# A change to a kernel

A Trainium2 kernel in raw Bass. Each change is traced through the code before it is run; then its result is given, and at the end why.

## The inputs

From the reference program:

~~~python
kernel_name = 'mk_recurrent_d1_jaxref_r8_b58ba0'
_drawn_inputs = setup_inputs
def setup_inputs(seed: int=0):
    np.random.seed(seed)
    _w = jnp.asarray
    def _L0_attn_setup():
        import jax, jax.numpy as jnp
        import numpy as np
        EMBED_DIM = 256
        NUM_HEADS = 32
        HEAD_DIM = EMBED_DIM // NUM_HEADS
        BATCH = 2
        SEQ_LEN = 256
        key = jax.random.key(seed)
        ks = jax.random.split(key, 5)
        scale = 1.0 / np.sqrt(EMBED_DIM)
        x = jax.random.normal(ks[0], (BATCH, SEQ_LEN, EMBED_DIM), dtype=jnp.float32)
        Wq = jax.random.normal(ks[1], (EMBED_DIM, EMBED_DIM), dtype=jnp.float32) * scale
        Wk = jax.random.normal(ks[2], (EMBED_DIM, EMBED_DIM), dtype=jnp.float32) * scale
        Wv = jax.random.normal(ks[3], (EMBED_DIM, EMBED_DIM), dtype=jnp.float32) * scale
        Wo = jax.random.normal(ks[4], (EMBED_DIM, EMBED_DIM), dtype=jnp.float32) * scale
        return {'x': x, 'Wq': Wq, 'Wk': Wk, 'Wv': Wv, 'Wo': Wo}
    _L0_attn_in = _L0_attn_setup()
    def _L0_ffn_setup():
        import jax, jax.numpy as jnp
        import numpy as np
        N_GROUP = 8
        TOPK_GROUP = 3
        TOP_K = 6
        ROUTED_SCALE = 1.0
        key = jax.random.key(seed)
        ks = jax.random.split(key, 8)
        B, S, H, I, E = (2, 256, 256, 128, 32)
        SI = 2 * I
        s = 0.02
        return {'hidden_states': jax.random.normal(ks[0], (B, S, H), jnp.float32), 'gate_weight': jax.random.normal(ks[1], (E, H), jnp.float32) * s, 'w1': jax.random.normal(ks[2], (E, I, H), jnp.float32) * s, 'w2': jax.random.normal(ks[3], (E, H, I), jnp.float32) * s, 'w3': jax.random.normal(ks[4], (E, I, H), jnp.float32) * s, 'sw1': jax.random.normal(ks[5], (SI, H), jnp.float32) * s, 'sw2': jax.random.normal(ks[6], (H, SI), jnp.float32) * s, 'sw3': jax.random.normal(ks[7], (SI, H), jnp.float32) * s}
    _L0_ffn_in = _L0_ffn_setup()
    _d = {'L0_attn_x': _L0_attn_in['x'], 'L0_attn_Wq': _L0_attn_in['Wq'], 'L0_attn_Wk': _L0_attn_in['Wk'], 'L0_attn_Wv': _L0_attn_in['Wv'], 'L0_attn_Wo': _L0_attn_in['Wo'], 'L0_ffn_gate_weight': _L0_ffn_in['gate_weight'], 'L0_ffn_w1': _L0_ffn_in['w1'], 'L0_ffn_w2': _L0_ffn_in['w2'], 'L0_ffn_w3': _L0_ffn_in['w3'], 'L0_ffn_sw1': _L0_ffn_in['sw1'], 'L0_ffn_sw2': _L0_ffn_in['sw2'], 'L0_ffn_sw3': _L0_ffn_in['sw3']}
    _x0 = _d['L0_attn_x']
    _d['L0_attn_x'] = jax.random.normal(jax.random.fold_in(jax.random.key(seed), 1), (8, 512, 256), dtype=_x0.dtype)
    del _x0
    return _d
def setup_inputs(seed=0):
    import zlib
    import numpy as np
    out = dict(_drawn_inputs(seed))
    spreads = {}
    factors = {'L0_attn_Wq': 7.196,
     'L0_attn_Wk': 7.267,
     'L0_attn_Wv': 7.167,
     'L0_attn_Wo': 7.189,
     'L0_ffn_gate_weight': 8.0,
     'L0_ffn_w1': 8.0,
     'L0_ffn_w2': 8.0,
     'L0_ffn_w3': 8.0,
     'L0_ffn_sw1': 7.606,
     'L0_ffn_sw2': 7.551,
     'L0_ffn_sw3': 7.53}
    for name, (base, spread) in spreads.items():
        noise = np.random.default_rng([zlib.crc32(name.encode()), seed]).standard_normal(out[name].shape)
        drawn = base * np.exp(spread * noise) if base else spread * noise
        out[name] = jnp.asarray(drawn.astype(out[name].dtype))
    for name, factor in factors.items():
        out[name] = (out[name] * factor).astype(out[name].dtype)
    return out
~~~

## The kernel

This version passes the check below. Parts that the changes do not touch are left out, as marked.

~~~python
from contextlib import ExitStack
import numpy as np
import concourse.bass as bass
from concourse import mybir
ALU = mybir.AluOpType
ACT = mybir.ActivationFunctionType
F32 = mybir.dt.float32
BF16 = mybir.dt.bfloat16
F16 = mybir.dt.float16
I32 = mybir.dt.int32
AX_X = mybir.AxisListType.X
P = 128
B, S, H = 8, 512, 256
T = B * S
TILES = T // P
TB = S // P
HC = H // P
E, I, SI = 32, 128, 256
GROUPS, TOP_GROUPS, TOP_K = 8, 3, 6
PER_GROUP = E // GROUPS
# ... lines 21 to 32 stand in the diff
X_UP, W_UP = 256.0, 64.0
PARTS = ((0, 0), (0, 1), (1, 0))
SLOT_RING = 8
ACCS = 2
class Item:
    def __init__(self, base, c, unroll):
        self.base, self.c, self.unroll = base, c, unroll
        self.n = base + c
        self.static = isinstance(base, int)
        self.slot = c % unroll
    def rounds(self, each, back=0):
        return self.base * (each // self.unroll) + each * ((self.c - back) // self.unroll)
    def behind(self, k):
        return not self.static or self.n >= k
def settle(eng, waited, item):
    if not item.static:
        eng.sem_inc(waited, 1)
def rolled(eng, total, unroll, peel, body):
    for c in range(peel):
        body(Item(0, c, unroll))
    if peel < total:
        with eng.Fori(peel // unroll, total // unroll) as r:
            for c in range(unroll):
                body(Item(r * unroll, c, unroll))
def registers(nc, engine, table, at, n, most):
# ... lines 58 to 64 stand in the diff
        for stage, lead in stages:
            if isinstance(base, int) and not 0 <= c + lead < total:
                continue
            item = Item(base, c + lead, unroll)
            if numbers:
                item.number = loaded[c + lead - least] if loaded else lambda n=item.n: numbers(n, 1)[0]
            stage(item)
    loop_to = (total - most) // unroll * unroll
    for s in range(-most, loop_from):
        step(0, s)
    with eng.Fori(loop_from // unroll, loop_to // unroll) as r:
        loaded = [lambda v=v: v for v in numbers(r * unroll + least, unroll + most - least)] if numbers else None
        for c in range(unroll):
            step(r * unroll, c, loaded)
    for s in range(loop_to, total - least):
        step(0, s)
def gated_attention_moe(nc, x, wq, wk, wvT, wo, gwT, wexp, sw13T, sw2T, out):
    with ExitStack() as ctx:
        def sb(name, shape, dt=F32):
            return ctx.enter_context(nc.sbuf_tensor(name, shape, dt))
        def sem(name):
            return ctx.enter_context(nc.semaphore(name))
# ... lines 87 to 90 left out
        acc_d = [nc.dram_tensor(f"acc{k}_d", [T + P, H], F32).ap() for k in range(ACCS)]
# ... lines 92 to 95 left out
        s_all = sb("s_all", [P, TILES * H])
# ... lines 97 to 102 left out
        def chunks(v, c=HC):
            return v.rearrange("p (c n) -> p c n", c=c)
        disp, xn, xnT = zip(*[(chunks(carve(TB * ROW), TB), chunks(carve(TB * H), TB), chunks(carve(HC * S)))
                              for _ in range(2)])
        raw_last = early[:, 0:EB * WEXP]
# ... lines 108 to 111 left out
        pad = sb("pad", [P, ROW])
        ident = sb("ident", [P, P])
        tri = sb("tri", [P, P], BF16)
        ones = sb("ones", [P, P], BF16)
        work = sb("work", [P, 9 * 512 + 2 * 1024])
        def part(at, n, c=None):
            return chunks(work[:, at:at + n], c) if c else work[:, at:at + n]
        g_s, a_s, p_s, r_s, m_s = (part(512 * k, 512, HC) for k in range(5))
        silu_s = [part(2560 + 512 * k, 512) for k in range(2)]
        hT_s = part(3584, 1024, HC)
# ... lines 122 to 132 stand in the diff
        gs, ggt, geq, gpref, gsel = (carve(gfull) for _ in range(5))
        expd = shifted
        cnt_et, inc_et, pos, wts = gt, eq, pref, scores
        sel16 = sb("sel16", [P, full], BF16)
        restart = sb("restart", [P, full])
# ... lines 138 to 153 left out
        w_off, w_col, w_row = tables
# ... lines 155 to 157 left out
        def last(k):
            return w_all[:, k * TB * H:(k + 1) * TB * H]
        accs_l = [[last((ACCS + 2) * k + n) for k in range(LAST_RING)] for n in range(ACCS)]
        g_l, o_l = ([last((ACCS + 2) * k + ACCS + n) for k in range(LAST_RING)] for n in range(2))
        ps = ctx.enter_context(nc.psum_tensor("ps", [P, 8, 512], F32))
        s_waited_dve, s_waited_pool, s_waited_sp = (sem(f"s_waited_{e}") for e in ("dve", "pool", "sp"))
        s_const = sem("s_const")
        s_w = sem("s_w")
        s_gw = sem("s_gw")
        s_wexp = sem("s_wexp")
        s_whi = sem("s_whi")
        s_wlo = sem("s_wlo")
        s_x = sems("s_x", B)
        s_stats = sem("s_stats")
        s_ln = sem("s_ln")
        s_var = sem("s_var")
# ... lines 174 to 183 left out
        s_sel = sem("s_sel")
        s_cnt = sem("s_cnt")
        s_pos = sem("s_pos")
# ... lines 187 to 192 left out
        s_g_ps, s_a_ps, s_s_ps, s_r_ps, s_m_ps = (sem(f"s_{n}_ps") for n in "gasrm")
        s_g, s_a, s_p, s_r, s_m = (sem(f"s_{n}") for n in "gaprm")
        s_ab_ps = sem("s_ab_ps")
        s_silu = sem("s_silu")
# ... lines 197 to 199 left out
        s_at_ps = sem("s_at_ps")
        s_at = sem("s_at")
# ... lines 202 to 206 left out
        s_zero = sem("s_zero")
# ... lines 208 to 211 left out
        s_add = sems("s_add", SLOT_RING)
# ... lines 213 to 215 left out
        s_out = sems("s_out", LAST_RING)
        def weights_of(b, low):
            return w16[:, bass.ds(b.n * (EB * 2 * WEXP), EB * 2 * WEXP)].rearrange(
                "p (e c) -> p e c", e=EB)[:, :, low * WEXP:(low + 1) * WEXP]
        def raw_weights(b, last):
            v = raw_last if last else w_all[:, bass.ds((b.n + 1) * (EB * WEXP), EB * WEXP)]
            return v.rearrange("p (e c) -> p e c", e=EB)
        block = ctx.enter_context(nc.Block())
        ENG = mybir.EngineType
        @block.sync
        def _(sp):
            for b in range(B):
                sp.dma_start(s_all[:, b * TB * H:(b + 1) * TB * H].rearrange("p (t c) -> p t c", c=H),
                             x_b[b]).then_inc(s_x[b], 16)
            def rows(b):
                sp.wait_ge(s_xn, b.n * TB + TB)
                settle(sp, s_waited_sp, b)
                if b.behind(2):
                    sp.wait_ge(s_disp[b.slot], b.rounds(16 * TB * TOP_K))
                sp.dma_start(disp[b.slot][:, :, 0:H], xn[b.slot]).then_inc(s_rows[b.slot], 16)
            rolled(sp, B, 2, 2, rows)
            sp.wait_ge(s_disp[0], 16 * TOP_K * TILES // 2)
            sp.wait_ge(s_at, 2 * (B - 1))
            sp.dma_start(raw_last, wexp[:, (B - 1) * EB * WEXP:]).then_inc(s_wexp, 16)
            sp.wait_ge(s_table, 1)
            with nc.allow_non_contiguous_dma(reason="three small tables"):
                for k in range(3):
                    sp.dma_start(table_d[k].rearrange("(c p) -> p c", p=P), table[:, k, :]).then_inc(s_table_d, 16)
            sp.wait_ge(s_table_d, 48)
            for k in range(3):
                sp.dma_start(tables[k][:, 1:1 + 2 * P], table_d[k:k + 1, :]).then_inc(s_tables, 16)
            sp.wait_ge(s_tables, 48)
            for k in range(2):
                sp.wait_ge(s_disp[k], 16 * TOP_K * TILES // 2)
            sp.wait_ge(s_pads, 32)
            sp.wait_ge(s_at, 2 * B)
            for k in range(2):
                sp.wait_ge(s_acc0[k], 16 * (B // 2))
            def load_slots(t, row):
                if t.behind(SLOT_RING):
                    sp.wait_ge(s_add[t.slot], t.rounds(16))
                sp.dma_start(slot[:, t.slot, :], slots_d[bass.ds(row, P), :]).then_inc(s_slot[t.slot], 16)
            def round_of_slots(base):
                for c, row in enumerate(registers(nc, ENG.SP, w_row, base, SLOT_RING, SLOTS - P)):
                    load_slots(Item(base, c, SLOT_RING), row)
            round_of_slots(0)
            sp.wait_ge(s_wlo, B)
            sp.dma_start(x_last.rearrange("p (b t c) -> p b t c", t=TB, c=H),
                         x.rearrange("(b t p) c -> p b t c", t=TB, p=P)).then_inc(s_xl, 16)
            with sp.Fori(1, SLOT_TILES // SLOT_RING) as r:
                round_of_slots(r * SLOT_RING)
            for k in range(SLOT_RING):
                sp.wait_ge(s_add[k], 16 * (SLOT_TILES // SLOT_RING))
            def load_last(b):
                for dst, src in zip(accs_l, acc_b):
                    sp.dma_start(dst[b.slot].rearrange("p (t c) -> p t c", c=H), src[b.n]).then_inc(s_fin[b.slot], 16)
            def store_out(b):
                sp.wait_ge(s_o, b.n + 1)
                sp.dma_start(out_b[b.n], o_l[b.slot].rearrange("p (t c) -> p t c", c=H)).then_inc(s_out[b.slot], 16)
            for c in range(LAST_RING):
                load_last(Item(0, c, LAST_RING))
            for c in range(B - LAST_RING):
                sp.wait_ge(s_gate, c + 1)
# ... lines 279 to 282 left out
            for k in range(LAST_RING):
                sp.wait_ge(s_out[k], 16 * (B // LAST_RING))
        @block.gpsimd
        def _(pool):
            pool.memset(ident[:], 0.0).then_inc(s_const, 1)
            pool.memset(pad[:], 0.0).then_inc(s_const, 1)
            pool.memset(tri[:], 1.0).then_inc(s_const, 1)
# ... lines 290 to 298 left out
            pool.affine_select(out=ident[:], in_=ident[:], compare_op=ALU.not_equal, fill=1.0,
                               base=0, pattern=[[-1, P]], channel_multiplier=1).then_inc(s_const, 1)
            pool.iota(pad[:, C_TOKEN:C_TOKEN + 1].bitcast(I32), pattern=[[0, 1]], base=T, channel_multiplier=1).then_inc(s_const, 1)
            pool.affine_select(out=tri[:], in_=tri[:], compare_op=ALU.is_gt, fill=0.0,
                               base=0, pattern=[[1, P]], channel_multiplier=-1).then_inc(s_const, 1)
            for r, n in ((restart, E), (restart4, TB), (restart8, GROUPS)):
                pool.memset(r[:].rearrange("p (t e) -> p t e", e=n)[:, :, 0:1], 0.0).then_inc(s_const, 1)
            def scatter_rows(b):
                pool.wait_ge(s_rows[b.slot], b.rounds(16) + 16)
                pool.wait_ge(s_extra, b.n + 1)
                settle(pool, s_waited_pool, b)
                for t in range(TB):
                    for k in range(TOP_K):
                        at = disp[b.slot][:, t, C_SLOT + k:C_SLOT + k + 1].bitcast(I32)
                        pool.indirect_dma_start(slots_d[:, :], bass.IndirectOffsetOnAxis(ap=at, axis=0),
                                                disp[b.slot][:, t, :], None, bounds_check=SLOTS - 1,
                                                oob_is_err=False).then_inc(s_disp[b.slot], 16)
            rolled(pool, B, 2, 0, scatter_rows)
            pool.wait_ge(s_zero, 16 * ACCS)
            def add_rows(t):
                if t.behind(ACCS):
                    pool.wait_ge(s_add[(t.slot - ACCS) % SLOT_RING], t.rounds(16, back=ACCS) + 16)
                pool.wait_ge(s_ey, t.n + 1)
# ... lines 322 to 328 stand in the diff
                pool.wait_ge(s_gate, b.n + 1)
                pool.tensor_tensor(g_l[b.slot], g_l[b.slot], s_all[:, bass.ds(b.n * (TB * H), TB * H)],
                                   ALU.mult).then_inc(s_sg, 1)
            rolled(pool, B, LAST_RING, 0, gate)
        @block.scalar
        def _(act):
# ... lines 335 to 338 left out
            def root(b):
                act.wait_ge(s_var, b.n + 1)
                act.activation(std[:], var[:], ACT.Sqrt).then_inc(s_std, 1)
            def turned(b):
                for n in range(2):
# ... lines 344 to 370 stand in the diff
                    act.wait_ge(s_y_ps, b.n * 2 + n + 1)
                    act.activation(y_s[b.slot][:, 2 * n:2 * n + 2, :],
                                   ps[:, 6 + n, :].rearrange("p (t c) -> p t c", c=H), ACT.Copy).then_inc(s_y, 1)
                act.wait_ge(s_r_ps, b.n + 1)
# ... lines 375 to 404 stand in the diff
                    act.wait_ge(s_eab_ps, t.n - 1)
                act.wait_ge(s_eT_ps, t.n + 1)
                act.activation(xT[t.slot % 2][:, 0], chunks(ps[:, t.slot % 2, 0:H]), ACT.Copy, scale=X_UP).then_inc(s_eThi, 1)
            def silu(t):
                if t.behind(2):
                    act.wait_ge(s_eh, t.n - 1)
                act.wait_ge(s_eab_ps, t.n + 1)
                act.activation(silu_e[t.slot % 2], ps[:, 2 + t.slot % 2, 0:I], ACT.Silu,
                               scale=1.0 / (X_UP * W_UP)).then_inc(s_esilu, 1)
            def turned_hidden(t):
                act.wait_ge(s_ehT_ps, t.n + 1)
                if t.behind(2):
                    act.wait_ge(s_ey_ps, t.n - 1)
# ... lines 418 to 427 stand in the diff
            def gate(b):
                act.wait_ge(s_sum, b.n * (ACCS - 1) + ACCS - 1)
                if b.behind(LAST_RING):
                    act.wait_ge(s_o, b.n - LAST_RING + 1)
                act.activation(g_l[b.slot], accs_l[0][b.slot], ACT.Silu).then_inc(s_gate, 1)
            rolled(act, B, LAST_RING, LAST_RING, gate)
        @block.tensor
        def _(pe):
            pe.wait_ge(s_const, 18)
            pe.wait_ge(s_gw, 16)
# ... lines 438 to 445 stand in the diff
                                              xn[b.slot][:, 2 * n + t, c * P:(c + 1) * P], ident[:])
                    mm.then_inc(s_xt_ps, 1)
                if b.behind(1):
                    pe.wait_ge(s_h, b.n * HC - 1)
                for t in range(TB):
                    if t % 2 == 0:
                        pe.wait_ge(s_xt, b.n * 2 + t // 2 + 1)
                    for c in range(HC):
# ... lines 454 to 459 stand in the diff
                        mm = pe.matmul(ps[:, bank, m * H:(m + 1) * H], lhs[:, k, m * P:(m + 1) * P], rhs[:, k, :],
                                       start=(k == 0), stop=(k == HC - 1))
                mm.then_inc(done, 1)
            def shared_up(b, m):
# ... lines 464 to 467 left out
                mm.then_inc(s_ab_ps, 1)
            def by_tile(b, bank, lhs, rhs, done):
                for n in range(2):
                    for t in range(2):
                        for k in range(HC):
                            at = (2 * n + t) * P
# ... lines 474 to 476 left out
            def batch(b, more=True):
                xb = xn[b.slot]
                if b.behind(1):
                    pe.wait_ge(s_m, b.n)
                for m in range(HC):
                    for t in range(TB):
                        mm = pe.matmul(ps[:, 0, m * H:(m + 1) * H], xb[:, t, m * P:(m + 1) * P], xb[:, t, :],
# ... lines 484 to 499 stand in the diff
                pe.wait_ge(s_a, b.n + 1)
                product(0, w_q, a_s, s_s_ps)
                if more:
                    turn(Item(b.base, b.c + 1, 2))
                pe.wait_ge(s_h, b.n * HC + HC)
                by_tile(b, 6, hT_s, sw2, s_y_ps)
                pe.wait_ge(s_p, b.n * HC + HC)
# ... lines 507 to 519 stand in the diff
            with pe.Fori(1, (B - 2) // 2) as r:
                for c in range(2):
                    batch(Item(r * 2, c, 2))
            batch(Item(0, B - 2, 2))
            batch(Item(0, B - 1, 2), more=False)
            pe.wait_ge(s_tables, 48)
            pe.wait_ge(s_wlo, B)
            pe.wait_ge(s_at, 2 * B)
            pe.wait_ge(s_y, 2 * B)
            def turn_rows(t):
                pe.wait_ge(s_slot[t.slot], t.rounds(16) + 16)
# ... lines 531 to 563 left out
        def _(dve):
            LN_STEPS = 8
            LINKS = 36
            def normal(b, var_done=None):
                base = b.n * LN_STEPS
                xb = s_all[:, bass.ds(b.n * (TB * H), TB * H)]
                for t in range(TB):
                    dve.bn_stats(stats[:, t, :], s_all[:, bass.ds(b.n * (TB * H) + t * H, H)]).then_inc(s_stats, 1)
                dve.wait_ge(s_stats, b.n * TB + TB)
                settle(dve, s_waited_dve, b)
                for t in range(TB):
                    ins = dve.bn_aggr(mv[:, t, :], stats[:, t, :])
                ins.then_inc(s_ln, 1)
                dve.wait_ge(s_ln, base + 1)
                dve.tensor_scalar(var[:], mv[:, :, 1], EPS, None, ALU.add).then_inc(s_var, 1)
            def normal_end(b):
                base = b.n * LN_STEPS
                dve.wait_ge(s_std, b.n + 1)
                dve.reciprocal(rough[:], std[:]).then_inc(s_ln, 1)
                dve.wait_ge(s_ln, base + 2)
                dve.tensor_tensor(newt[:], rough[:], rough[:], ALU.mult).then_inc(s_ln, 1)
                dve.wait_ge(s_ln, base + 3)
                dve.tensor_tensor(newt[:], newt[:], var[:], ALU.mult).then_inc(s_ln, 1)
                dve.wait_ge(s_ln, base + 4)
                dve.tensor_scalar(newt[:], newt[:], -0.5, 1.5, ALU.mult, ALU.add).then_inc(s_ln, 1)
                dve.wait_ge(s_ln, base + 5)
                dve.tensor_tensor(rstd[:], rough[:], newt[:], ALU.mult).then_inc(s_ln, 3)
                dve.wait_ge(s_ln, base + LN_STEPS)
                if b.behind(2):
                    dve.wait_ge(s_rows[b.slot], b.rounds(16))
                    dve.wait_ge(s_g_ps, b.n - 1)
                for t in range(TB):
                    dve.tensor_scalar(xn[b.slot][:, t, :], s_all[:, bass.ds(b.n * (TB * H) + t * H, H)],
                                      mv[:, t, 0:1], rstd[:, t:t + 1], ALU.subtract, ALU.mult).then_inc(s_xn, 1)
            links = {"n": 0, "b": None}
            def then(ins):
                links["n"] += 1
                ins.then_inc(s_chain, 1)
                dve.wait_ge(s_chain, links["b"].n * LINKS + links["n"])
            def by(v, n):
                return v.rearrange("p (t e) -> p t e", e=n)
            def spread(v, n):
                return v.unsqueeze(2).to_broadcast([P, v.shape[1], n])
            def choose(vals, n, k, above, same, prefix, chosen, again):
                settle(dve, s_waited_dve, links["b"])
                for t in range(TB):
                    ins = dve.max(top8[:, t, :], vals[:, t * n:(t + 1) * n])
# ... lines 611 to 619 left out
            def route(b):
                links["n"], links["b"] = 0, b
                dve.wait_ge(s_lg, b.n + 1)
                then(dve.tensor_reduce(row1[:], by(logits, E), AX_X, ALU.max))
                dve.tensor_tensor(by(shifted, E), by(logits, E), spread(row1[:], E), ALU.subtract).then_inc(s_shift, 1)
                dve.wait_ge(s_exp, b.n + 1)
                then(dve.tensor_reduce(row2[:], by(expd, E), AX_X, ALU.add))
                then(dve.reciprocal(row3[:], row2[:]))
                then(dve.tensor_tensor(by(scores, E), by(expd, E), spread(row3[:], E), ALU.mult))
                then(dve.tensor_reduce(gs, scores.rearrange("p (n g) -> p n g", g=PER_GROUP), AX_X, ALU.max))
                choose(gs, GROUPS, TOP_GROUPS, ggt, geq, gpref, gsel, restart8[:])
                then(dve.tensor_tensor(masked.rearrange("p (n g) -> p n g", g=PER_GROUP),
                                       scores.rearrange("p (n g) -> p n g", g=PER_GROUP),
                                       gsel.unsqueeze(2).to_broadcast([P, gfull, PER_GROUP]), ALU.mult))
                choose(masked, E, TOP_K, gt, eq, pref, sel, restart[:])
                dve.tensor_copy(sel16[:], sel).then_inc(s_sel, 1)
# ... lines 636 to 647 stand in the diff
                then(dve.tensor_tensor(pos, pos, sel, ALU.mult))
                settle(dve, s_waited_dve, b)
                for t in range(TB):
                    ins = dve.max(top8[:, t, :], pos[:, t * E:(t + 1) * E])
                then(ins)
                if b.behind(2):
                    dve.wait_ge(s_disp[b.slot], b.rounds(16 * TB * TOP_K))
# ... lines 655 to 662 left out
                ins = dve.tensor_tensor(d[:, :, C_WEIGHT:C_WEIGHT + E], by(wts, E), spread(row3[:], E), ALU.mult)
                ins.then_inc(s_extra, 1)
# ... lines 665 to 667 left out
            def hidden(b, m):
                dve.wait_ge(s_silu, b.n * HC + m + 1)
                dve.tensor_tensor(hT_s[:, m, :], silu_s[m], ps[:, 5 + 2 * m, :], ALU.mult).then_inc(s_h, 1)
            def low_weights(b, last):
                dve.wait_ge(s_whi, b.n + 1)
# ... lines 673 to 685 stand in the diff
                dve.wait_ge(s_mx, b.n + 1)
                dve.tensor_scalar(nmx[:], mx[:], -SCALE, None, ALU.mult).then_inc(s_nmx, 1)
                dve.wait_ge(s_ex, b.n * HC + HC)
                dve.reciprocal(rinv[:], rsum[:]).then_inc(s_ri, 1)
# ... lines 690 to 706 stand in the diff
                then(dve.tensor_tensor(used[:], first[:], used[:], ALU.subtract))
                then(dve.tensor_scalar(padded_i[:], used[:], float(P - 1), None, ALU.add))
                then(dve.tensor_scalar(padded_i[:], padded_i[:], -P, None, ALU.bitwise_and))
                then(dve.tensor_copy(padded[:], padded_i[:]))
                then(dve.tensor_tensor_scan(ends[:], padded[:], padded[:], 0.0, ALU.add, ALU.bypass))
                then(dve.scalar_tensor_tensor(shift[:], first[:], -1.0, ends[:], ALU.add, ALU.subtract))
                then(dve.tensor_scalar(ends[:], ends[:], 1.0 / P, None, ALU.mult))
                dve.memset(jump[:, E - 1:E], float(SLOTS))
                then(dve.tensor_tensor(jump[:, 0:E - 1], shift[:, 1:E], shift[:, 0:E - 1], ALU.subtract))
                for c in range(2):
                    ins = dve.tensor_scalar(pairs[:, c, :], ends[:], tile_f[:, c:c + 1], None, ALU.is_le)
                then(ins)
                dve.tensor_reduce(expert[:], pairs[:], AX_X, ALU.add)
                then(dve.tensor_tensor(jumps[:], pairs[:], jump[:].unsqueeze(1).to_broadcast([P, 2, E]), ALU.mult))
                then(dve.tensor_reduce(begin[:], jumps[:], AX_X, ALU.add))
                then(dve.scalar_tensor_tensor(begin[:], tile_f[:], float(P), begin[:], ALU.mult, ALU.add))
                then(dve.tensor_scalar(begin[:], begin[:], shift[:, 0:1], None, ALU.add))
                then(dve.tensor_scalar(expert[:], expert[:], float(E - 1), None, ALU.min))
# ... lines 725 to 740 stand in the diff
                for c in range(2):
# ... lines 742 to 748 stand in the diff
                                         ALU.mult, ALU.subtract).then_inc(s_eT, 1)
            def hidden_rows(t):
                dve.wait_ge(s_esilu, t.n + 1)
                if t.behind(2):
                    dve.wait_ge(s_ehT_ps, t.n - 1)
                dve.scalar_tensor_tensor(h_e[t.slot % 2], ps[:, 2 + t.slot % 2, I:2 * I], 1.0 / (X_UP * W_UP),
                                         silu_e[t.slot % 2], ALU.mult, ALU.mult).then_inc(s_eh, 1)
# ... lines 756 to 761 left out
            def sum_y(b):
                dve.wait_ge(s_fin[b.slot], b.rounds(16 * ACCS) + 16 * ACCS)
                a = [v[b.slot] for v in accs_l]
                for k in range(1, ACCS):
                    dve.tensor_tensor(a[0], a[0], a[k], ALU.add).then_inc(s_sum, 1)
                    if k < ACCS - 1:
                        dve.wait_ge(s_sum, b.n * (ACCS - 1) + k)
# ... lines 769 to 804 left out
~~~

## The check

Each version is built for the chip and then run in the instruction-level simulator with its race detector on. The run must end, and the outputs must be finite and agree with the reference within bounds. A version can fail by a data race, a semaphore race, a deadlock, NaN or inf, wrong values, a read of memory that it has not written, or a refusal by the build. The simulator fills memory that was never written with NaN and refuses most reads of bytes that still belong to an earlier tile. The race detector takes semaphore waits and drains, with what follows from them, as order. Queue order serves between TensorE's matmuls and transposes, except in the row-tile case below; on another engine it does not order a compute instruction's write after an earlier compute instruction's read, whatever the distance. It also counts as data races, when nothing orders them, two engines on one PSUM bank and 32-partition quadrant, reads included; two matmuls from different row tiles of one tiling mode into one bank and quadrant; and two Pool instructions in which different Q7 cores both read or both write the same 16 partitions, the cores being counted from each operand's start partition. A wait on an engine's compute instruction covers its earlier compute instructions. Most reads of SBUF or PSUM bytes last written under another tensor's name are refused, padding included.

## Change 1, to the kernel above

~~~diff
--- before.py
+++ after.py
@@ -21,12 +21,20 @@
 HEAD_DIM = 8
 SCALE = 1.0 / float(np.sqrt(HEAD_DIM))
 EPS = 1e-5
-SLOT_TILES = T * TOP_K // P + E
 REGION = P + T
 SLOTS = E * REGION + P
 EXTRA = 48
 ROW = H + EXTRA
 C_WEIGHT, C_TOKEN, C_SLOT = H, H + E, H + E + 1
+LAST_RING = 4
+WEXP = HC * 2 * I + H
+EB = E // B
+X_UP, W_UP = 256.0, 64.0
+PARTS = ((0, 0), (0, 1), (1, 0))
+SLOT_RING = 12
+OUT_RING = 6
+ACCS = 3
+SLOT_TILES = -(-(T * TOP_K // P + E) // SLOT_RING) * SLOT_RING
 LAST_RING = 4
 WEXP = HC * 2 * I + H
 EB = E // B
@@ -58,7 +66,7 @@
     return nc.values_load_multi_w_load_instructions(
         table[0:1, bass.ds(at + 1, n)], engines=[engine], min_val=0, max_val=most,
         skip_runtime_bounds_check_because="the tables' entries are bounded where they are computed")[1]
-def skewed(eng, total, stages, numbers=None, loop_from=2 * SLOT_RING, unroll=SLOT_RING):
+def skewed(eng, total, stages, numbers=None, loop_from=SLOT_RING, unroll=SLOT_RING):
     most = max(lead for _, lead in stages)
     least = min(lead for _, lead in stages)
     def step(base, c, loaded=None):
@@ -122,11 +130,15 @@
         y_s = [part(4608 + 1024 * k, 1024, TB) for k in range(2)]
         mx, nmx, rsum, rinv = (sb(n, [P, HC]) for n in ("mx", "nmx", "rsum", "rinv"))
         slot = part(0, SLOT_RING * ROW, SLOT_RING)
-        xT = [part(2432 + 256 * k, 256).bitcast(F16).rearrange("p (s c n) -> p s c n", s=2, c=HC) for k in range(2)]
-        silu_e = [part(2944 + 128 * k, 128) for k in range(2)]
-        h_e = [part(3200 + 128 * k, 128) for k in range(2)]
-        hT_e = [chunks(part(3456 + 128 * k, 128).bitcast(F16), 2) for k in range(2)]
-        y_e = part(3712, SLOT_RING * H, SLOT_RING)
+        at = SLOT_RING * ROW
+        xT = [part(at + H * k, H).bitcast(F16).rearrange("p (s c n) -> p s c n", s=2, c=HC) for k in range(2)]
+        at += 2 * H
+        silu_e, h_e = ([part(at + (2 * n + k) * I, I) for k in range(2)] for n in range(2))
+        at += 4 * I
+        hT_e = [chunks(part(at + I * k, I).bitcast(F16), 2) for k in range(2)]
+        at += 2 * I
+        y_e = part(at, OUT_RING * H, OUT_RING)
+        assert at + OUT_RING * H <= work.shape[1]
         w16 = w_all[:].bitcast(F16)
         full, gfull = TB * E, TB * GROUPS
         logits, shifted, scores, masked, gt, eq, pref, sel = (carve(full) for _ in range(8))
@@ -322,7 +334,7 @@
                 settle(pool, s_waited_pool, t)
                 to = slot[:, t.slot, C_TOKEN:C_TOKEN + 1].bitcast(I32)
                 pool.indirect_dma_start(acc_d[t.slot % ACCS][:, :], bass.IndirectOffsetOnAxis(ap=to, axis=0),
-                                        y_e[:, t.slot, :], None, bounds_check=T + P - 1, oob_is_err=False,
+                                        y_e[:, t.slot % OUT_RING, :], None, bounds_check=T + P - 1, oob_is_err=False,
                                         compute_op=ALU.add).then_inc(s_add[t.slot], 16)
             rolled(pool, SLOT_TILES, SLOT_RING, SLOT_RING, add_rows)
             def gate(b):
@@ -344,27 +356,40 @@
                     act.wait_ge(s_xt_ps, b.n * 2 + n + 1)
                     act.activation(xnT[b.slot][:, :, 2 * n * P:(2 * n + 2) * P].rearrange("p c (t n) -> p t c n", t=2),
                                    ps[:, 2 + n, :].rearrange("p (t c n) -> p t c n", t=2, c=HC), ACT.Copy).then_inc(s_xt, 1)
+            def gate_scores(b):
                 act.wait_ge(s_lg_ps, b.n + 1)
                 if b.behind(1):
                     act.wait_ge(s_shift, b.n)
                 act.activation(logits, ps[:, 4, 0:full], ACT.Copy).then_inc(s_lg, 1)
-            def batch(b, last=False, normal=True):
                 act.wait_ge(s_shift, b.n + 1)
                 act.activation(expd, shifted, ACT.Exp).then_inc(s_exp, 1)
+            def high_weights(b, last):
+                act.wait_ge(s_wexp, b.n * 16 + 16)
+                if b.behind(1):
+                    act.wait_ge(s_wlo, b.n)
+                act.activation(weights_of(b, 0), raw_weights(b, last), ACT.Copy, scale=W_UP).then_inc(s_whi, 1)
+            def batch(b, normal=True, last=False):
                 if not last:
                     act.dma_start(w_all[:, bass.ds((b.n + 1) * (EB * WEXP), EB * WEXP)],
                                   wexp[:, bass.ds(b.n * (EB * WEXP), EB * WEXP)]).then_inc(s_wexp, 16)
                 act.wait_ge(s_g_ps, b.n + 1)
                 act.activation(g_s, chunks(ps[:, 0, :]), ACT.Copy).then_inc(s_g, 1)
-                for m in range(HC):
-                    act.wait_ge(s_ab_ps, b.n * HC + m + 1)
-                    act.activation(silu_s[m], ps[:, 4 + 2 * m, :], ACT.Silu).then_inc(s_silu, 1)
+                act.wait_ge(s_ab_ps, b.n * HC + 1)
+                act.activation(silu_s[0], ps[:, 4, :], ACT.Silu).then_inc(s_silu, 1)
+                act.wait_ge(s_a_ps, b.n + 1)
+                act.activation(a_s, chunks(ps[:, 1, :]), ACT.Copy).then_inc(s_a, 1)
+                act.wait_ge(s_ab_ps, b.n * HC + 2)
+                act.activation(silu_s[1], ps[:, 6, :], ACT.Silu).then_inc(s_silu, 1)
                 if not last:
                     turned(Item(b.base, b.c + 1, 2))
                 act.wait_ge(s_nmx, b.n + 1)
                 for c in range(HC):
                     act.activation(p_s[:, c, :], ps[:, 0, c * H:(c + 1) * H], ACT.Exp, bias=nmx[:, c:c + 1],
                                    scale=SCALE, accum_out=rsum[:, c:c + 1]).then_inc(s_ex, 1)
+                if last:
+                    high_weights(b, last)
+                else:
+                    gate_scores(Item(b.base, b.c + 1, 2))
                 for n in range(2):
                     if n == 0 and b.behind(2):
                         act.wait_ge(s_acc0[b.slot], b.rounds(16))
@@ -375,30 +400,37 @@
                 act.activation(r_s, chunks(ps[:, 1, :]), ACT.Copy).then_inc(s_r, 1)
                 act.wait_ge(s_y, b.n * 2 + 2)
                 act.dma_start(acc_b[0][b.n], y_s[b.slot]).then_inc(s_acc0[b.slot], 16)
+                act.wait_ge(s_m_ps, b.n + 1)
+                act.activation(m_s, chunks(ps[:, 0, :]), ACT.Copy).then_inc(s_m, 1)
+                for n in range(2):
+                    act.wait_ge(s_at_ps, b.n * 2 + n + 1)
+                    act.activation(s_all[:, bass.ds(b.n * (TB * H) + n * 2 * H, 2 * H)], ps[:, 2 + n, :], ACT.Copy).then_inc(s_at, 1)
                 if normal:
                     root(Item(b.base, b.c + 2, 2))
-                act.wait_ge(s_wexp, b.n * 16 + 16)
-                if b.behind(1):
-                    act.wait_ge(s_wlo, b.n)
-                act.activation(weights_of(b, 0), raw_weights(b, last), ACT.Copy, scale=W_UP).then_inc(s_whi, 1)
+                if not last:
+                    high_weights(b, last)
             root(Item(0, 0, 2))
+            turned(Item(0, 0, 2))
+            gate_scores(Item(0, 0, 2))
             root(Item(0, 1, 2))
-            turned(Item(0, 0, 2))
             act.wait_ge(s_const, 18)
             act.dma_start(acc_d[0][T:, :], pad[:, 0:H]).then_inc(s_zero, 16)
             act.dma_start(slots_d[E * REGION:, :], pad[:]).then_inc(s_pads, 16)
+            def zeros(a):
+                act.dma_start(a.rearrange("(t p) c -> p t c", p=P),
+                              pad[:, 0:H].unsqueeze(1).to_broadcast([P, TILES + 1, H])).then_inc(s_zero, 16)
             batch(Item(0, 0, 2))
             act.dma_start(slots_d[0:E * REGION, :].rearrange("(e r) c -> r e c", r=REGION)[0:P],
                           pad[:].unsqueeze(1).to_broadcast([P, E, ROW])).then_inc(s_pads, 16)
             batch(Item(0, 1, 2))
-            for a in acc_d[1:]:
-                act.dma_start(a.rearrange("(t p) c -> p t c", p=P),
-                              pad[:, 0:H].unsqueeze(1).to_broadcast([P, TILES + 1, H])).then_inc(s_zero, 16)
+            zeros(acc_d[1])
             with act.Fori(1, (B - 2) // 2) as r:
                 for c in range(2):
                     batch(Item(r * 2, c, 2))
+            for a in acc_d[2:]:
+                zeros(a)
             batch(Item(0, B - 2, 2), normal=False)
-            batch(Item(0, B - 1, 2), last=True, normal=False)
+            batch(Item(0, B - 1, 2), normal=False, last=True)
             act.wait_ge(s_tables, 48)
             def high_rows(t):
                 if t.behind(2):
@@ -418,10 +450,10 @@
                 act.activation(hT_e[t.slot % 2][:, 0], ps[:, 4 + t.slot % 2, 0:P], ACT.Copy).then_inc(s_ehThi, 1)
             def weigh(t):
                 column = t.number()
-                if t.behind(SLOT_RING):
-                    act.wait_ge(s_add[t.slot], t.rounds(16))
+                if t.behind(OUT_RING):
+                    act.wait_ge(s_add[(t.slot - OUT_RING) % SLOT_RING], t.rounds(16, back=OUT_RING) + 16)
                 act.wait_ge(s_ey_ps, t.n + 1)
-                act.activation(y_e[:, t.slot, :], ps[:, 6 + t.slot % 2, 0:H], ACT.Copy,
+                act.activation(y_e[:, t.slot % OUT_RING, :], ps[:, 6 + t.slot % 2, 0:H], ACT.Copy,
                                scale=slot[:, t.slot, bass.ds(column + C_WEIGHT, 1)]).then_inc(s_ey, 1)
             skewed(act, SLOT_TILES, [(high_rows, 2), (silu, 1), (turned_hidden, 0), (weigh, -1)],
                    lambda at, n: registers(nc, ENG.Activation, w_col, at, n, E - 1))
@@ -438,8 +470,8 @@
             def turn(b):
                 for n in range(2):
                     pe.wait_ge(s_xn, b.n * TB + 2 * n + 2)
-                    if n == 1 and b.behind(1):
-                        pe.wait_ge(s_pos, b.n)
+                    if n == 0 and b.behind(2):
+                        pe.wait_ge(s_at, b.n * 2 - 2)
                     for t in range(2):
                         for c in range(HC):
                             mm = pe.transpose(ps[:, 2 + n, (t * HC + c) * P:(t * HC + c + 1) * P],
@@ -454,6 +486,10 @@
                         mm = pe.matmul(ps[:, 4, t * E:(t + 1) * E], xnT[b.slot][:, c, t * P:(t + 1) * P],
                                        g_w[:, c, :], start=(c == 0), stop=(c == HC - 1))
                 mm.then_inc(s_lg_ps, 1)
+            def count(b):
+                pe.wait_ge(s_sel, b.n + 1)
+                pe.matmul(ps[:, 5, 0:full], ones[:], sel16[:], start=True, stop=True)
+                pe.matmul(ps[:, 5, full:2 * full], tri[:], sel16[:], start=True, stop=True).then_inc(s_cnt, 1)
             def product(bank, lhs, rhs, done):
                 for m in range(HC):
                     for k in range(HC):
@@ -484,16 +520,12 @@
                                        start=(t == 0), stop=(t == TB - 1))
                 mm.then_inc(s_g_ps, 1)
                 pe.wait_ge(s_lg, b.n + 1)
+                pe.wait_ge(s_pos, b.n + 1)
                 shared_up(b, 0)
                 pe.wait_ge(s_g, b.n + 1)
                 if b.behind(1):
                     pe.wait_ge(s_r, b.n)
                 product(1, g_s, w_k, s_a_ps)
-                pe.wait_ge(s_sel, b.n + 1)
-                if b.behind(1):
-                    pe.wait_ge(s_at, b.n * 2)
-                pe.matmul(ps[:, 3, 0:full], ones[:], sel16[:], start=True, stop=True)
-                pe.matmul(ps[:, 3, full:2 * full], tri[:], sel16[:], start=True, stop=True).then_inc(s_cnt, 1)
                 if b.behind(1):
                     pe.wait_ge(s_y, b.n * 2)
                 shared_up(b, 1)
@@ -507,13 +539,16 @@
                 product(1, p_s, w_o, s_r_ps)
                 pe.wait_ge(s_r, b.n + 1)
                 product(0, w_vT, r_s, s_m_ps)
+                if more:
+                    count(Item(b.base, b.c + 1, 2))
                 pe.wait_ge(s_m, b.n + 1)
                 if more:
                     pe.wait_ge(s_xt, b.n * 2 + 4)
                 else:
-                    pe.wait_ge(s_pos, b.n + 1)
+                    pe.wait_ge(s_at, b.n * 2)
                 by_tile(b, 2, xnT[b.slot], m_s, s_at_ps)
             turn(Item(0, 0, 2))
+            count(Item(0, 0, 2))
             pe.wait_ge(s_w, 16 * 6)
             batch(Item(0, 0, 2))
             batch(Item(0, 1, 2))
@@ -636,12 +671,12 @@
             def place(b):
                 et = "p (e t) -> p e t"
                 dve.wait_ge(s_cnt, b.n + 1)
-                then(dve.tensor_copy(cnt_et.rearrange("p (e t) -> p t e", t=TB), by(ps[:, 3, 0:full], E)))
+                then(dve.tensor_copy(cnt_et.rearrange("p (e t) -> p t e", t=TB), by(ps[:, 5, 0:full], E)))
                 then(dve.tensor_tensor_scan(inc_et, restart4[:], cnt_et, 0.0, ALU.mult, ALU.add))
                 then(dve.tensor_tensor(cnt_et, inc_et, cnt_et, ALU.subtract))
                 then(dve.tensor_tensor(cnt_et.rearrange(et, t=TB), cnt_et.rearrange(et, t=TB), spread(first[:], TB), ALU.add))
                 dve.tensor_tensor(first[:], first[:], inc_et.rearrange(et, t=TB)[:, :, TB - 1], ALU.add)
-                ins = dve.tensor_tensor(by(pos, E), by(ps[:, 3, full:2 * full], E),
+                ins = dve.tensor_tensor(by(pos, E), by(ps[:, 5, full:2 * full], E),
                                         cnt_et.rearrange("p (e t) -> p t e", t=TB), ALU.add)
                 ins.then_inc(s_pos, 1)
                 dve.wait_ge(s_pos, b.n + 1)
@@ -673,13 +708,7 @@
                 dve.scalar_tensor_tensor(weights_of(b, 1), raw_weights(b, last), W_UP, weights_of(b, 0),
                                          ALU.mult, ALU.subtract).then_inc(s_wlo, 1)
             def batch(b, more=True, last=False):
-                route(b)
                 hidden(b, 0)
-                dve.wait_ge(s_a_ps, b.n + 1)
-                dve.tensor_copy(a_s, chunks(ps[:, 1, :])).then_inc(s_a, 1)
-                place(b)
-                if last:
-                    slot_tiles()
                 hidden(b, 1)
                 dve.wait_ge(s_s_ps, b.n + 1)
                 dve.tensor_reduce(mx[:], chunks(ps[:, 0, :]), AX_X, ALU.max).then_inc(s_mx, 1)
@@ -690,17 +719,15 @@
                 dve.wait_ge(s_ri, b.n + 1)
                 for c in range(HC):
                     dve.tensor_scalar(p_s[:, c, :], p_s[:, c, :], rinv[:, c:c + 1], None, ALU.mult).then_inc(s_p, 1)
+                if not last:
+                    route(Item(b.base, b.c + 1, 2))
+                    place(Item(b.base, b.c + 1, 2))
                 if more:
                     normal(Item(b.base, b.c + 2, 2))
-                dve.wait_ge(s_m_ps, b.n + 1)
-                dve.tensor_copy(m_s, chunks(ps[:, 0, :])).then_inc(s_m, 1)
-                if more:
                     normal_end(Item(b.base, b.c + 2, 2))
-                if not last:
-                    low_weights(b, False)
-                for n in range(2):
-                    dve.wait_ge(s_at_ps, b.n * 2 + n + 1)
-                    dve.tensor_copy(s_all[:, bass.ds(b.n * (TB * H) + n * 2 * H, 2 * H)], ps[:, 2 + n, :]).then_inc(s_at, 1)
+                elif not last:
+                    slot_tiles()
+                low_weights(b, last)
             def slot_tiles():
                 links["n"], links["b"] = 0, Item(0, B, 2)
                 then(dve.tensor_copy(used[:], first_i[:]))
@@ -725,16 +752,20 @@
                 dve.tensor_scalar(table[:, 0, :], expert[:], float(2 * WEXP), None, ALU.mult)
                 dve.tensor_copy(table[:, 1, :], expert[:])
                 dve.tensor_scalar(table[:, 2, :], begin[:], float(SLOTS - P), None, ALU.min).then_inc(s_table, 1)
-            for c in range(2):
-                dve.wait_ge(s_x[c], 16)
-                normal(Item(0, c, 2))
-                normal_end(Item(0, c, 2))
-            for c in range(2, B):
-                dve.wait_ge(s_x[c], 16)
+            dve.wait_ge(s_x[0], 16)
+            normal(Item(0, 0, 2))
+            normal_end(Item(0, 0, 2))
             dve.wait_ge(s_const, 18)
             dve.tensor_copy(tile_f[:], tile_i[:])
             dve.tensor_copy(token[:], token_i[:])
             dve.tensor_copy(first[:], first_i[:])
+            route(Item(0, 0, 2))
+            place(Item(0, 0, 2))
+            dve.wait_ge(s_x[1], 16)
+            normal(Item(0, 1, 2))
+            normal_end(Item(0, 1, 2))
+            for c in range(2, B):
+                dve.wait_ge(s_x[c], 16)
             batch(Item(0, 0, 2))
             batch(Item(0, 1, 2))
             with dve.Fori(1, (B - 2) // 2) as r:
@@ -742,7 +773,6 @@
                     batch(Item(r * 2, c, 2))
             batch(Item(0, B - 2, 2), more=False)
             batch(Item(0, B - 1, 2), more=False, last=True)
-            low_weights(Item(0, B - 1, 2), True)
             def low_rows(t):
                 dve.wait_ge(s_eThi, t.n + 1)
                 dve.scalar_tensor_tensor(xT[t.slot % 2][:, 1], chunks(ps[:, t.slot % 2, 0:H]), X_UP, xT[t.slot % 2][:, 0],
~~~

### Trace

1. Hunks in order.
- Constants: adds SLOT_RING = 12, OUT_RING = 6, ACCS = 3 and a rounded SLOT_TILES.
- `skewed`: loop_from becomes SLOT_RING.
- Work area: the parts after `slot` are laid out from `at`, and y_e gets OUT_RING slots.
- Pool `add_rows`: y_e index modulo OUT_RING.
- ACT: gate_scores and high_weights are split out. a_s, m_s and the s_all write-back move in from DVE. Zeroing goes through `zeros`, and `weigh` gets a new wait.
- PE: `count` goes to bank 5, `turn` waits on s_at, and waits in `batch` change.
- DVE: route/place run one batch ahead, slot_tiles moves, and the prologue is reordered.

2. Which constants hold? The first hunk adds eight net lines (12 to 20), and the next header is `-58 +66`, again an offset of eight. So nothing between those hunks is removed. The hunk's trailing context is `LAST_RING = 4`, `WEXP`, `EB`. After it the unchanged file continues with `X_UP, W_UP`, `PARTS`, `SLOT_RING = 8`, `ACCS = 2`. These old assignments run after the new block, so the final values are SLOT_RING = 8, ACCS = 2 and OUT_RING = 6. SLOT_TILES was computed while SLOT_RING was 12: 192 + 32 = 224, rounded up to 19 * 12 = 228. It stays 228.

3. Does the build still accept the layout? With 8 slots of ROW = 304, `at` = 2432. xT takes it to 2944, silu_e/h_e to 3456, hT_e to 3712, and y_e ends at 5248. `work` has 4608 + 2048 = 6656 columns, so the assert holds. The default arguments of `skewed` are evaluated after the override, giving loop_from = 8 and unroll = 8.

4. Zeroing: `acc_d` has two tensors. s_zero gets 16 from the tail of acc_d[0] and 16 from zeros(acc_d[1]), while `acc_d[2:]` is empty. Pool waits `16 * ACCS` = 32, which is met.

5. Phase one, PSUM. Bank 5 holds counts for b+1. `count` follows product r of batch b, and PE has already waited `s_h` at b*2+2, so hidden has finished with bank 5. `shared_up(b, 0)` overwrites it after `pe.wait_ge(s_pos, b.n + 1)`, which covers DVE's reads. Banks 2 and 3: turn(b') waits s_at >= 2b'-2, which is the write-back of batch b'-2, while by_tile(b'-1) is issued after turn(b') and after s_xt. For the last batch, s_at >= 14 covers batch 6. Bank 1: `s_a` precedes the overwrite by r, and `s_r` precedes the next a. Bank 0: the wait on s_m at the next G guards ACT's new read.

6. Phase one, progress. Prologue: DVE normal(0) leads to ACT root(0), turned(0) and gate_scores(0). PE then does count(0) from s_sel, and DVE place(0) proceeds. ACT root(1) follows, fed by normal(1). In a middle batch b = 3, DVE route(4) waits on ACT gate_scores(4), which comes after turned(4) and the exponentials. place(4) waits on count(4), after s_r, and ACT supplies r_s without needing place. normal_end(5) waits on root(5), which ACT reaches after m_s and the two write-backs; PE gives those after s_m and s_xt. high_weights(3) then feeds low_weights(3). No cycle appears in the printed lines.

7. Last batches. Batch 6 runs route(7), place(7), then slot_tiles, so the links base Item(0, B) still comes last. `place`'s end is partly left out, so the padding of its chain to LINKS cannot be read. high_weights(7) waits s_wlo >= 7, which low_weights(6) gives. SP loads raw_last after s_at >= 14, which ACT gives in batch 6, before it waits for s_wexp = 128. That closes.

8. Slot phase: who may overwrite y_e? Item.slot is c % 8, and both sides index `t.slot % OUT_RING`. Tiles 0 to 5 use slots 0 to 5, tile 6 uses 0, tile 7 uses 1, and tile 8 (slot 0) uses 0 again. Since 8 is not a multiple of 6, the distance back to the last user at tile 8 is 2, not 6.

9. The wait for tile 8: `act.wait_ge(s_add[(t.slot - OUT_RING) % SLOT_RING], t.rounds(16, back=OUT_RING) + 16)`. The index is (0-6)%8 = 2 and the value is 16*((8-6)//8)+16 = 16. That is tile 2's scatter. y_e[:, 0] was last handed to tile 6's scatter, which signals s_add[6].

10. Is tile 6's scatter ordered before that write in another way? add_rows(6) waits for s_add[4] and s_ey >= 7, then starts a DMA reading y_e[:, 0]. ACT's earlier high_rows(11) depends on slot 3 being reloaded, hence on s_add[3] >= 16. Among the loads, that of tile 14 is the first that would need s_add[6]. PE's skew is in left-out lines, yet reaching tile 14 before tile 8's product would need a six-tile lead over two xT buffers, whose users are guarded per two tiles. Pool's own chain runs only two back and ACT does not wait on it. So ACT's write for tile 8 and the DMA read for tile 6 are unordered. The Trainium skill's DMA page gives only the completion semaphore as proof that a DMA has ended, and s_add[6] is not awaited. Tile 9 repeats this with tile 7.

11. Counts at the end: SP's `Fori(1, SLOT_TILES // SLOT_RING)` is 228 // 8 = 28, so tiles 0 to 223 are loaded and s_slot[0] stops at 448. Pool's `rolled` likewise adds 224 tiles. ACT's `skewed` has loop_to = (228-2)//8*8 = 224, then static steps through tile 227. high_rows(224) needs s_eT_ps for a tile whose turn_rows waits `s_slot[0]` >= 16*28+16 = 464. That never comes, so the engines hang at tile 224.

12. Weighing: two faults follow from the surviving `SLOT_RING = 8`. The unordered reuse of y_e slot 0 is met at tile 8 on every schedule, since the detector goes by order rather than timing. The hang is also certain but comes 216 tiles later. The forecast is a data race on y_e, with the hang as the next candidate should the detector report only after the run.

Verdict before the run: it fails with a data race (chance of passing: 3 in 100).

### Result

The version failed with a semaphore race.

~~~text
SemaphoreRace: SP (I-95) increments semaphore 106:s_wexp from 112 to 128 and is not ordered after Activation (I-984)'s wait for it >= 112, which can be met by Activation (I-947) (incremented it to 112) and also by this update: on hardware the wait may pass after either.
~~~

## Trying a fix

SP's raw_last load raises s_wexp from 112 to 128. Activation's wait for 112 is high_weights of batch 6, counting seven loads. SP starts after s_at >= 14. The change moved the s_at write-backs to Activation, ahead of high_weights(6); before, DVE's low_weights(6) preceded them and followed s_whi. Now s_at proves nothing about that wait. SP's load can be made to follow it: waiting for s_whi >= B - 1 supplies this, since high_weights(6) raises s_whi to 7 after its wait; high_weights(7) still follows the load.

Steps 9 to 11 name two further faults, mended here: effective SLOT_RING 8 meets OUT_RING 6 and 228 tiles. Ring 12 cannot simply survive: Item.rounds computes 16 // 12 = 1. Setting 8 and 4 gives 224 tiles and matching slots.

~~~diff
--- before.py
+++ after.py
@@ -32,6 +32,6 @@
 X_UP, W_UP = 256.0, 64.0
 PARTS = ((0, 0), (0, 1), (1, 0))
-SLOT_RING = 12
-OUT_RING = 6
+SLOT_RING = 8
+OUT_RING = 4
 ACCS = 3
 SLOT_TILES = -(-(T * TOP_K // P + E) // SLOT_RING) * SLOT_RING
@@ -249,4 +249,5 @@
             sp.wait_ge(s_disp[0], 16 * TOP_K * TILES // 2)
             sp.wait_ge(s_at, 2 * (B - 1))
+            sp.wait_ge(s_whi, B - 1)
             sp.dma_start(raw_last, wexp[:, (B - 1) * EB * WEXP:]).then_inc(s_wexp, 16)
             sp.wait_ge(s_table, 1)
~~~

The s_whi wait orders SP's increment after Activation's wait and adds no cycle, because high_weights(6) needs only the first seven loads and s_wlo = 6. With 224 tiles every load has a consumer. Since 4 divides 8, weigh waits for the scatter that last read its y_e slot; y_e ends at 4736 of 6656 columns. The left-out PE and DVE slot loops under loop_from = 8 remain the main risk; a pass is likely. Chance of passing: 77 in 100.

The patched version passed the check.

The pass confirms the patch as a whole, not run on a chip: the `s_whi` wait cures the semaphore race, and no run isolates the ring edits. The load gives up its overlap with batch 6's `high_weights`, and two of the six output slots are given up, with the ring of 12, which took effect only in `SLOT_TILES`. `ACCS = 3` stays dead: the repeated constants still set 8 and 2. They remain to be mended, together with `rounds` if 12 is wanted.

## Why change 1 failed

This load was ordered after neither. Before the change, DVE's `low_weights(b, False)` ahead of its `s_at` copies gave the first order.

The Trainium skill's DMA page supports the rule: with two DMAs in flight on one semaphore, early completions of one can fill the other's count. A chip could convert stale weights.

The y_e slots have a rule too: the wait has to show that the slot's last user has finished; here it awaits that user's own semaphore. With `t.slot % OUT_RING` as the index, that needs the slot count to divide the ring.

The trace in hindsight. Step 7 went wrong: "SP loads raw_last after s_at >= 14, which ACT gives in batch 6, before it waits for s_wexp = 128. That closes." It checked that the load could progress, and looked only at the wait for 128. The wait for 112, later in batch 6 on ACT, was not tested against SP's increment.

Step 6 had already put the write-backs before `high_weights`. Comparing that with the DVE lines that the change removed would have shown the lost order.

Step 12's ranking fails too: batch 6 comes before any slot tile. The y_e reuse and the stop at tile 224 follow from the repeated `SLOT_RING = 8`, but no run reported either. The patched version has neither by the printed arithmetic: 4 divides 8, and 224 / 8 = 28.

To carry over. When a semaphore's increments move to another engine or another place in its program, list what each wait on it used to imply. Then check each wait for at least a count, whoever raises the semaphore: every increment that the wait does not count, and that could help to meet it in a counted one's place, has to be ordered after that wait, or after the increments that it counted.
